# A change to a kernel

A Trainium2 kernel in raw Bass. Each change is traced through the code before it is run; then its result is given, and at the end why.

## The inputs

From the reference program:

~~~python
kernel_name = 'mk_sandwich_d4_jaxref_r8_0198a7'
~~~

The reference program's inputs, by name, type and shape:

~~~text
L0_attn_x: float32 [8, 256, 128]
L0_attn_w_q: float32 [128, 1024]
L0_attn_w_k: float32 [128, 1024]
L0_attn_w_v: float32 [128, 2048]
L0_attn_w_a: float32 [128, 16]
L0_attn_w_b: float32 [128, 16]
L0_attn_w_g: float32 [128, 2048]
L0_attn_w_out: float32 [2048, 128]
L0_attn_A_log: float32 [16]
L0_attn_dt_bias: float32 [16]
L0_attn_conv_q: float32 [1024, 4]
L0_attn_conv_k: float32 [1024, 4]
L0_attn_conv_v: float32 [2048, 4]
L0_attn_norm_w: float32 [128]
L0_ffn_wqkv: float32 [2, 128, 1536]
L0_ffn_q_scale: float32 [2, 64]
L0_ffn_k_scale: float32 [2, 64]
L0_ffn_wo: float32 [2, 512, 128]
L0_ffn_ln_g: float32 [2, 128]
L0_ffn_ln_b: float32 [2, 128]
L0_ffn_w1: float32 [2, 128, 682]
L0_ffn_b1: float32 [2, 682]
L0_ffn_w2: float32 [2, 341, 128]
L0_ffn_b2: float32 [2, 128]
L1_attn_W1_q: float32 [64, 256]
L1_attn_W2_q: float32 [64, 256]
L1_attn_W1_k: float32 [64, 128]
L1_attn_W2_k: float32 [64, 128]
L1_attn_Wv: float32 [128, 128]
L1_attn_bv: float32 [128]
L1_attn_Wo: float32 [128, 128]
L1_attn_bo: float32 [128]
L1_ffn_w1_w: float32 [512, 128]
L1_ffn_w1_s: float32 [512]
L1_ffn_w2_w: float32 [512, 128]
L1_ffn_w2_s: float32 [512]
L1_ffn_h1_w: float32 [512, 512]
L1_ffn_h1_s: float32 [512]
L1_ffn_h2_w: float32 [512, 512]
L1_ffn_h2_s: float32 [512]
L1_ffn_w3_w: float32 [128, 512]
L1_ffn_w3_s: float32 [128]
L2_attn_Wq: float32 [128, 1024]
L2_attn_Wk: float32 [128, 1024]
L2_attn_Wv: float32 [128, 1024]
L2_attn_Wo: float32 [1024, 128]
L2_ffn_gate_W: float32 [128, 8]
L2_ffn_gate_b: float32 [8]
L2_ffn_expert_W: float32 [8, 128, 128]
L2_ffn_expert_b: float32 [8, 128]
L3_attn_ln1_w: float32 [128]
L3_attn_ln1_b: float32 [128]
L3_attn_ln2_w: float32 [128]
L3_attn_ln2_b: float32 [128]
L3_attn_m1_W_in: float32 [512, 128]
L3_attn_m1_conv_w: float32 [256, 4]
L3_attn_m1_conv_b: float32 [256]
L3_attn_m1_W_xp: float32 [136, 256]
L3_attn_m1_W_dt: float32 [256, 8]
L3_attn_m1_dt_b: float32 [256]
L3_attn_m1_A_log: float32 [256, 64]
L3_attn_m1_D: float32 [256]
L3_attn_m1_W_out: float32 [128, 256]
L3_attn_m2_W_in: float32 [512, 128]
L3_attn_m2_conv_w: float32 [256, 4]
L3_attn_m2_conv_b: float32 [256]
L3_attn_m2_W_xp: float32 [136, 256]
L3_attn_m2_W_dt: float32 [256, 8]
L3_attn_m2_dt_b: float32 [256]
L3_attn_m2_A_log: float32 [256, 64]
L3_attn_m2_D: float32 [256]
L3_attn_m2_W_out: float32 [128, 256]
L3_ffn_w_gate: int32 [384, 128]
L3_ffn_w_up: int32 [384, 128]
L3_ffn_w_down: int32 [128, 384]
~~~

## The kernel

This version passes the check below. Parts that the changes do not touch are left out, as marked.

~~~python
from contextlib import ExitStack
import concourse.bass as bass
from concourse import mybir
F32 = mybir.dt.float32
BF16 = mybir.dt.bfloat16
I32 = mybir.dt.int32
ALU = mybir.AluOpType
ACT = mybir.ActivationFunctionType
AXX = mybir.AxisListType.X
P = 128
B, T, D = 8, 256, 128
NT = B * T // P
TPB = T // P
# ... lines 14 to 18 left out
        sb = lambda name, shape, dt=F32: ctx.enter_context(nc.sbuf_tensor(name, shape, dt))
        self.banks = ctx.enter_context(nc.psum_tensor("banks", [P, 8, 512], F32))
        self.bank = [self.banks[:, i, :] for i in range(8)]
        self.X = sb("residual", [P, NT, D])
        self.Y = sb("block_out", [P, NT, D])
        self.HT = sb("norm_featmajor", [P, B, PAD + T])
        self.H = sb("norm", [P, NT, D])
        self.ident = sb("ident", [P, P])
# ... lines 27 to 33 left out
    def sb(self, name, shape, dt=F32):
        return self.ctx.enter_context(self.nc.sbuf_tensor(f"{name}_{self.id}", shape, dt))
# ... lines 36 to 48 left out
def across(ap, n):
    return ap.unsqueeze(1).to_broadcast([ap.shape[0], n, *ap.shape[1:]])
# ... lines 51 to 72 left out
def layer_norm_steps(nc, dve, src, stats, mv, rstd, var_ready, rstd_ready, r, apply):
    HALF = NT // 2
    for half in range(2):
# ... lines 76 to 82 left out
        cols = slice(half * HALF, (half + 1) * HALF)
# ... lines 84 to 88 left out
def normalise(k, add_y=False, make_ht=True, src=None, affine=None, norm=True, meanwhile=None):
# ... lines 90 to 92 left out
    with Part(k) as p:
# ... lines 94 to 97 left out
        H = k.H
# ... lines 99 to 102 left out
        with nc.Block() as block:
# ... lines 104 to 108 left out
            def _(pool):
                nc.gpsimd.memset(half[:], -0.5)
                pool.drain()
                for n in range(2 * rounds):
                    cols = slice(n % 2 * NT // 2, (n % 2 + 1) * NT // 2)
# ... lines 114 to 179 left out
        normalise(k, add_y, meanwhile=weights)
# ... lines 181 to 249 left out
        normalise(k, add_y, meanwhile=weights)
# ... lines 251 to 289 left out
def lay_out_experts(i, d, np):
    E = 8
# ... lines 292 to 297 left out
def ffn_experts(k, add_y):
# ... lines 299 to 301 left out
    with Part(k) as p:
# ... lines 303 to 305 left out
        S, M, W, V = (p.sb(n, [P, NT, E]) for n in ("score", "mask", "weight", "tmp"))
# ... lines 307 to 309 left out
        AT = p.sb("weighted_act", [P, 2, E, D])
# ... lines 311 to 330 left out
        normalise(k, add_y, meanwhile=weights)
# ... lines 332 to 489 left out
def flash_attn(k, add_y):
# ... lines 491 to 493 left out
    HG = 4
    NP = H // HG
    with Part(k) as p:
# ... lines 497 to 504 left out
        PT = p.sb("weighted_keymajor", [P, 2, HG * TPB, P])
        OT = p.sb("heads_out_featmajor", [P, 2, CB, T])
# ... lines 507 to 541 left out
        normalise(k, add_y, meanwhile=weights)
        with nc.Block() as block:
            @block.tensor
            def _(pe):
                pe.wait_ge(loaded, 96)
                def project(b, slot, n, i, o):
                    if i == 0:
                        pe.wait_ge(xb_ready, b + 1)
                    if n < 8:
                        for h in range(2):
                            c = n % 4 * 2 + h
                            mm = nc.tensor.matmul(o[:, h * T:(h + 1) * T], w["qk"[n // 4]][:, c * P:(c + 1) * P], xb[:, slot],
                                                  start=True, stop=True)
                    else:
                        t, h = (n - 8) // 2, (n - 8) % 2
                        mm = nc.tensor.matmul(o, xb[:, slot, t * P:(t + 1) * P], w["v"][:, h * 512:(h + 1) * 512],
# ... lines 558 to 563 left out
                def score(b, slot, j, u):
# ... lines 565 to 568 left out
                    for h in range(HG):
                        c, r = (j * HG + h) // 2, h % 2 * DK
                        mm = nc.tensor.matmul(k.bank[2 * u + h % 2][:, h // 2 * T:(h // 2 + 1) * T],
# ... lines 572 to 574 left out
                def turn(b, slot, j, u):
# ... lines 576 to 579 left out
                    for h in range(HG):
                        for kt in range(TPB):
                            at = h * TPB + kt
                            mm = nc.tensor.transpose(k.bank[4 + at // 4][:, at % 4 * P:(at % 4 + 1) * P],
                                                     SW[:, u, h, kt * P:(kt + 1) * P], k.ident[:])
                    mm.then_inc(turned, 1)
                def last_projection(slot, parts):
                    for n in parts:
                        t, c = n // CB, n % CB
                        mm = nc.tensor.matmul(k.bank[6][:, 256 + t * D:256 + (t + 1) * D], OT[:, slot, c, t * P:(t + 1) * P],
                                              wo[:, c, :], start=c == 0, stop=c == CB - 1)
                    return mm
                def values(b, slot, j, u):
# ... lines 593 to 596 left out
                    for h in range(HG):
                        hd = j * HG + h
                        at = h % 2 * 2 + h // 2
                        for kt in range(TPB):
                            mm = nc.tensor.matmul(k.bank[6][h % 2 * DK:(h % 2 + 1) * DK, h // 2 * P:(h // 2 + 1) * P],
                                                  v2[:, slot, kt, hd * DK:(hd + 1) * DK], PT[:, u, at * TPB + kt, :],
                                                  start=kt == 0, stop=kt == TPB - 1)
                    if u == 1 and j % 2 == 0 and not (isinstance(b, int) and b == 0):
                        mm = last_projection(1 - slot, range(4 * j, 4 * j + 8))
# ... lines 606 to 659 left out
                def out(b, slot, j, u):
                    act.wait_ge(heads, (b * NP + j) * 2 + u + 1)
                    if j == 2 and u == 1 and not (isinstance(b, int) and b == 0):
                        out_block(b - 1)
                    nc.scalar.activation(OT[:, slot, 2 * j:2 * j + 2, u * P:(u + 1) * P],
                                         k.bank[6][:, 0:2 * P].rearrange("p (c t) -> p c t", t=P), ACT.Copy).then_inc(heads_out, 1)
# ... lines 666 to 773 left out
def plucker_attn(k, add_y):
# ... lines 775 to 779 left out
    with Part(k) as p:
# ... lines 781 to 785 left out
        HALF, STEP = H // 2, P + DH
# ... lines 787 to 794 left out
        E = p.sb("probs", [P, 2, 4, T + P])
        rsum = p.sb("rsum", [P // 2, 2, T])
        OT = p.sb("heads_out_featmajor", [P, T])
# ... lines 798 to 801 left out
        ot_ready, final, done = (p.sem(n) for n in ("ot_ready", "final", "done"))
# ... lines 803 to 810 left out
        normalise(k, add_y, meanwhile=weights)
        with nc.Block() as block:
            @block.tensor
            def _(pe):
                pe.wait_ge(loaded, 80)
                def out_of(pe, b, g):
# ... lines 817 to 822 left out
                    for r in range(4):
                        h = 4 * g + r
                        first, last = h % HALF == 0, h % HALF == HALF - 1
# ... lines 826 to 909 left out
            def _(dve):
# ... lines 911 to 946 left out
                def spread(b):
                    if not (isinstance(b, int) and b == 0):
                        dve.wait_ge(heads, b * G)
                    for t in range(TPB):
                        for a in range(2):
                            cols = slice(a * P // 2, (a + 1) * P // 2)
# ... lines 953 to 1068 left out
def window_attention_layer(k, l, add_y):
    nc, H, DK, HALF = k.nc, 8, 64, 32
    CB, HG, NU, W0, W1 = H * DK // P, 4, 2, P, 192
    with Part(k) as p:
# ... lines 1073 to 1083 left out
        E = p.sb("probs", [P, 2, HG, W0 + T])
# ... lines 1085 to 1088 left out
        OT = p.sb("heads_out_featmajor", [P, CB, T])
# ... lines 1090 to 1119 left out
        with nc.Block() as block:
            @block.tensor
            def _(pe):
# ... lines 1123 to 1181 left out
                def turn_out(b, u):
                    pe.wait_ge(q["heads_out"], b * NU + u + 1)
                    for n in range(2 * TPB):
                        c, t = 2 * u + n // TPB, n % TPB
                        i = nc.tensor.transpose(k.bank[7][:, n * P:(n + 1) * P], O[:, t, c * P:(c + 1) * P], k.ident[:])
                    i.then_inc(q["o_turned"], 1)
# ... lines 1188 to 1218 left out
            def _(act):
                def move_v(b):
                    act.wait_ge(q["read_out"], b * TPB + TPB)
                    after(act, "heads", b * NU)
                    nc.scalar.activation(v[:], raw[:, :, 2, :], ACT.Copy).then_inc(q["v_moved"], 1)
                def read_out(b, t):
# ... lines 1225 to 1228 left out
                    nc.scalar.activation(raw[:, t], k.banks[:, 4:7, :], ACT.Copy).then_inc(q["read_out"], 1)
                def copy_turned(b, n):
                    act.wait_ge(q["turned"], b * 4 + n + 1)
                    nc.scalar.activation(qkT[:, n // 2, :, 0:P], k.bank[n].rearrange("p (c t) -> p c t", c=CB),
                                         ACT.Copy).then_inc(q["t_act"], 1)
# ... lines 1234 to 1242 left out
                def copy_probs(b, u):
                    for n in (0, 1):
                        act.wait_ge(q["p_turned"], (b * NU + u) * 3 + n + 1)
                        nc.scalar.activation(ET[:, u, 4 * n:4 * n + 4, :], k.bank[TB + n].rearrange("p (a t) -> p a t", t=P),
                                             ACT.Copy).then_inc(q["pt_act"], 1)
                def copy_out(b, u):
                    act.wait_ge(q["o_turned"], b * NU + u + 1)
                    nc.scalar.activation(OT[:, 2 * u:2 * u + 2, :], k.bank[7].rearrange("p (c t) -> p c t", t=T),
                                         ACT.Copy).then_inc(q["ot_ready"], 1)
# ... lines 1252 to 1271 left out
            def _(pool):
# ... lines 1273 to 1280 left out
                def front(b):
# ... lines 1282 to 1288 left out
                    for t in range(TPB):
                        pool.wait_ge(q["normed"], b * TPB + t + 1)
                        for a in range(2):
                            g.tensor_tensor(qk[:, t, a], qn[:, t, a], across(tab[:, t, a, 0, :], H), ALU.mult).then_inc(q["turned_part"], 1)
# ... lines 1293 to 1296 left out
            def _(dve):
# ... lines 1298 to 1351 left out
                def out(b, u):
                    dve.wait_ge(q["heads"], b * NU + u + 1)
                    vv.reciprocal(rs[:, u], rs[:, u])
                    dve.drain()
                    for t in range(TPB):
                        i = vv.tensor_tensor(O[:, t, u * 256:(u + 1) * 256].rearrange("p (h d) -> p h d", d=DK),
                                             hout[:, t], over(rs[:, u, :, t], DK), ALU.mult)
                    i.then_inc(q["heads_out"], 1)
                def add_y(b):
                    dve.wait_ge(q["final"], b + 1)
                    y = k.Y[:, bass.ds(b * TPB, TPB), :]
                    vv.tensor_tensor(y, k.bank[7][:, 0:TPB * D].rearrange("p (t d) -> p t d", d=D), y, ALU.add).then_inc(q["y_added"], 1)
                    dve.drain()
# ... lines 1365 to 1393 left out
def window_ffn_layer(k, l):
    nc, KB, CH = k.nc, 3, 512
    NCH, bpc = B * T // CH, CH // T
    with Part(k) as p:
# ... lines 1398 to 1409 left out
        with nc.Block() as block:
# ... lines 1411 to 1435 left out
            def _(dve):
                dve.sem_inc(out, 1)
# ... lines 1438 to 1440 left out
                with dve.Fori(0, NCH) as c:
                    for ob in range(KB):
                        dve.wait_ge(gated, c * KB + ob + 1)
                        nc.vector.scalar_tensor_tensor(out=hid[:, ob, :], in0=k.bank[ob], scalar=b1[:, 0, ob:ob + 1],
                                                       in1=gate[:, ob, :], op0=ALU.add, op1=ALU.mult).then_inc(prod, 1)
                    dve.wait_ge(down, c + 1)
                    y = k.Y[:, bass.ds(c * (CH // P), CH // P), :]
                    nc.vector.tensor_tensor(y, k.bank[6].rearrange("p (t d) -> p t d", d=D), y, ALU.add).then_inc(out, 1)
# ... lines 1449 to 1464 left out
    merge = f((row // 32 == col // 32) & (row // 16 % 2 == 1) & (col // 16 % 2 == 0))
    d["l0a_merge"] = merge[:, r // 16 % 2 == 0]
def gated_delta(k, add_y):
    normalise(k, add_y)
    nc, H, DK, DV, HG = k.nc, 16, 64, 128, 4
    NG = H // HG
    NQ = B * NG
    KD, VD = H * DK, H * DV
    TH = NT * H
    LAG, DEPTH, RING, BK, BLOCKS = 2, 4, 4, 16, 8
    with Part(k) as p:
        wq, wk, wv = p.sb("wq", [P, KD]), p.sb("wk", [P, KD]), p.sb("wv", [P, VD])
        wg, wout = p.sb("wg", [P, VD]), p.sb("wout", [P, H, D])
        tri, hide, ident = p.sb("tri", [P, 2, P]), p.sb("hide", [P, P], BF16), p.sb("ident_bf16", [P, P], BF16)
        merge, halves, taps = p.sb("merge", [P, 64]), p.sb("halves", [P, 2]), p.sb("taps", [P, 32, 4])
        expo = p.sb("exponents", [P, 2 * 2 * HG])
        g, nbeta, lam, nlam, dlast = (p.sb(n, [P, TH]) for n in ("g", "minus_beta", "lam", "minus_lam", "decay_to_end"))
        delta_prologue(k, p, dict(wq=wq, wk=wk, wv=wv, wg=wg, wout=wout, tri=tri, hide=hide, ident=ident, merge=merge,
                                  halves=halves, taps=taps, expo=expo, g=g, nbeta=nbeta, lam=lam, nlam=nlam, dlast=dlast))
        qk, v = p.sb("qk", [P, RING, 4, T]), p.sb("v", [P, RING, TPB, HG, DV])
        AT, PT = p.sb("A_turned", [P, RING, TPB, HG, P]), p.sb("QK_turned", [P, RING, TPB, HG, P])
# ... lines 1486 to 1489 left out
        sse, rn = p.sb("norms", [P, RING, TPB, 2 * HG]), p.sb("norm_powers", [P, RING, TPB, 2 * HG])
        snb, sp, rq2 = (p.sb(n, [P, RING, TPB, HG]) for n in ("minus_beta_k", "beta_k", "q_power"))
        Tm, TT = p.sb("inv", [P, 2, TPB, HG, P]), p.sb("inv_turned", [P, 2, TPB, HG, P])
        step4, step5, step6 = (p.sb(f"steps{l}", [P, TPB, HG, P]) for l in (4, 5, 6))
        N, U = p.sb("blocks", [64, BK, BK]), p.sb("blocks_inv", [64, BK, BK])
# ... lines 1495 to 1505 stand in the diff
        def wait(eng, name, n):
            if isinstance(n, int) and n <= 0:
                return
            eng.wait_ge(q[name], n)
        def quads(eng, step, start):
            at = lambda b, hg: (b * NG + hg, b, hg)
            start()
            for s in range(NG):
                step(*[at(0, s - n) if s >= n else None for n in range(DEPTH)])
            with eng.Fori(1, B) as b:
                for s in range(NG):
# ... lines 1517 to 1526 stand in the diff
            @block.sync
            def _(sp_):
                def step(a, x1, x2, x3):
                    if a is not None:
                        qa, b, hg = a
                        wait(sp_, "AP", 2 * qa + 2)
                        for r in range(BLOCKS):
                            rows = slice(r * BK, (r + 1) * BK)
                            sp_.dma_start(blocks[0, r].rearrange("l j i -> j l i"),
                                          AT[rows, hg, :, :, rows].rearrange("j c h i -> j (c h) i")).then_inc(q["passed"], 16)
                        wait(sp_, "passed", 16 * BLOCKS * (qa + 1))
                        wait(sp_, "inverted", qa)
                        sp_.dma_start(N[:], blocks[0].rearrange("r l j i -> (r l) j i")).then_inc(q["there"], 16)
                        wait(sp_, "inverted", qa + 1)
                        wait(sp_, "zeroed", qa + 1)
                        sp_.dma_start(blocks[1].rearrange("r l j i -> (r l) j i"), U[:]).then_inc(q["passing"], 16)
                        wait(sp_, "passing", 16 * (qa + 1))
                        for r in range(BLOCKS):
                            rows = slice(r * BK, (r + 1) * BK)
                            sp_.dma_start(TT[rows, hg % 2, :, :, rows].rearrange("j c h i -> j (c h) i"),
                                          blocks[1, r].rearrange("l j i -> j l i")).then_inc(q["back"], 16)
                quads(sp_, step, lambda: None)
            @block.tensor
            def _(pe):
                mm, tr = nc.tensor.matmul, nc.tensor.transpose
                hd = lambda bank, h: k.bank[bank][:, h * P:(h + 1) * P]
                part = lambda h: slice(h % 2 * 64, h % 2 * 64 + 64)
                def project(a, n):
                    qa, b, hg = a
                    if n < 2:
                        wait(pe, "vtok", 2 * qa - 1 + n)
# ... lines 1558 to 1569 stand in the diff
                    x = k.HT[:, bass.ds(b, 1), PAD:].rearrange("p a t -> p (a t)")
                    for m in range(2):
                        i = mm(k.bank[4 + n % 2][:, m * T:(m + 1) * T], w[:, (first + m) * P:(first + m + 1) * P], x,
                               start=True, stop=True)
                    i.then_inc(q["proj"], 1)
                def decays(a, c):
# ... lines 1576 to 1578 left out
                    mm(k.bank[6 + c], tri[:, 1, :], flat(rD[:, c]), start=True, stop=False)
                    mm(k.bank[6 + c], ident[:], across(hide[:], HG), start=False, stop=True).then_inc(q["Dps"], 1)
# ... lines 1581 to 1594 left out
                def products(a, c):
# ... lines 1596 to 1601 left out
                    pe.sem_inc(q["through_pe"], 1)
                    cols = slice(c * P, (c + 1) * P)
# ... lines 1604 to 1608 left out
                def turn_v(a, c):
                    qa = a[0]
                    wait(pe, "gate", 2 * (qa - LAG) + c + 1)
                    if c == 0:
                        wait(pe, "silu_v", qa + 1)
                        wait(pe, "conv", 4 * qa + 3)
                    else:
                        wait(pe, "conv", 4 * qa + 4)
                    for h in range(HG):
                        i = tr(hd(4 + c, h), vT[:, h, c * P:(c + 1) * P], k.ident[:])
                    i.then_inc(q["vturn"], 1)
                def merge_y(e, l, c):
# ... lines 1621 to 1625 left out
                        wait(pe, "z", 2 * qe)
                    elif l == 1:
                        wait(pe, "T32", qe + 1)
                    else:
# ... lines 1630 to 1638 stand in the diff
                    s = (16, 32, 64)[l]
                    wait(pe, "Ystep", 6 * qe + 2 * l + c + 1)
# ... lines 1641 to 1657 stand in the diff
                def solve(e, c):
                    qe, b, hg = e
                    wait(pe, "TTc", 4 * qe + 2 + c + 1)
                    if c == 0:
                        wait(pe, "vtok", 2 * qe + 1)
                    else:
                        wait(pe, "w1", qe + 1)
                    for h in range(HG):
                        i = mm(hd(c, h), TT[:, hg % 2, c, h, :], v[:, hg, c, h, :], start=True, stop=True)
                    i.then_inc(q["dps"], 1)
                def outputs(e, c):
# ... lines 1669 to 1672 left out
                    for h in range(HG):
                        i = mm(hd(2, h), PT[:, hg, c, h, :], v[:, hg, c, h, :], start=True, stop=True)
                    i.then_inc(q["Ops"], 1)
                def state(e):
                    qe, b, hg = e
                    wait(pe, "wd", qe + 1)
# ... lines 1679 to 1682 left out
                def from_state(e):
                    qe, b, hg = e
                    wait(pe, "S", qe + 1)
                    wait(pe, "TTc", 4 * qe + 4)
                    pe.sem_inc(q["through_pe"], 1)
                    for w in range(2):
                        for h in range(HG):
                            n = h // 2
                            i = mm(k.bank[h % 2 * 3][:, w * 256 + n * P:w * 256 + (n + 1) * P], qk[part(h), hg, 2 - 2 * w + n, P:],
                                   S[part(h), n, :], start=True, stop=True)
                    i.then_inc(q["KSQS"], 1)
                def turn_y(a, e, c):
                    qe = e[0]
                    wait(pe, "y", 2 * qe + c + 1)
                    if c == 0:
                        wait(pe, "gate", 2 * qe + 1)
                        if a is not None:
                            wait(pe, "vtok", 2 * a[0] + 1)
                    elif a is not None:
                        wait(pe, "conv", 4 * a[0] + 1)
# ... lines 1703 to 1722 stand in the diff
                    if x3:
                        turn_y(x1, x3, 0)
                    if x1:
# ... lines 1726 to 1728 left out
                        merge_y(x2, 0, 1)
                        merge_t(x2, 0, 0)
                        merge_t(x2, 0, 1)
# ... lines 1732 to 1739 stand in the diff
                    if x0:
                        project(x0, 1)
                    if x3:
                        turn_y(x0, x3, 1)
                    if x2:
                        merge_t(x2, 1, 0)
                        merge_t(x2, 1, 1)
# ... lines 1747 to 1753 stand in the diff
                        merge_t(x2, 2, 0)
                    if x0:
                        sum_squares(x0)
# ... lines 1757 to 1774 left out
                        project_gate(x0, x2, 1)
                    if x0:
                        turn_v(x0, 0)
# ... lines 1778 to 1783 stand in the diff
                def tap3(a, n):
                    qa, b, hg = a
                    wait(act, "proj", 4 * qa + n + 1)
# ... lines 1787 to 1791 left out
                    act.sem_inc(q["through_act"], 1)
                    first = (hg * 2, 8 + hg * 2, 16 + hg * 4, 18 + hg * 4)[n]
                    for m in range(2):
                        dst = (qk[:, hg, m], qk[:, hg, 2 + m], vT[:, m], vT[:, 2 + m])[n]
                        i = fn(dst, k.bank[4 + n % 2][:, m * T:(m + 1) * T], ACT.Identity, scale=taps[:, first + m, 3:4])
                    i.then_inc(q["tap3"], 1)
                def exp_decay(a, c):
                    qa = a[0]
                    wait(act, "Dps", 2 * qa + c + 1)
                    fn(flat(Dm[:, c]), k.bank[6 + c], ACT.Exp).then_inc(q["Dexp"], 1)
                def silu_qk(a):
                    qa, b, hg = a
                    wait(act, "conv", 4 * qa + 2)
                    wait(act, "ssps", qa)
                    x = qk[:, hg].rearrange("p n t -> p (n t)")
                    fn(x, x, ACT.Silu).then_inc(q["silu_qk"], 1)
                def square_qk(a):
# ... lines 1809 to 1812 left out
                    fn(sq[:].rearrange("p n t -> p (n t)"), x, ACT.Square).then_inc(q["sq"], 1)
                def silu_v(a):
                    wait(act, "conv", 4 * a[0] + 4)
                    x = vT[:].rearrange("p n t -> p (n t)")
                    fn(x, x, ACT.Silu).then_inc(q["silu_v"], 1)
                def copy_k(a):
                    qa, b, hg = a
                    wait(act, "kturn", qa + 1)
                    fn(ktok[:, hg].rearrange("p n t -> p (n t)"), k.bank[7][:, 0:2 * P], ACT.Copy).then_inc(q["ktok"], 1)
                def copy_v(a, c):
                    qa, b, hg = a
                    wait(act, "vturn", 2 * qa + c + 1)
                    wait(act, "rn", qa + 1)
                    act.sem_inc(q["through_act"], 1)
                    for h in range(HG):
                        i = fn(v[:, hg, c, h, :], k.bank[4 + c][:, h * P:(h + 1) * P], ACT.Identity,
                               scale=rn[:, hg, c, HG + h:HG + h + 1])
                    i.then_inc(q["vtok"], 1)
# ... lines 1831 to 1838 stand in the diff
                    wait(act, "y", 2 * (qe - 1) + c + 1)
                    fn(flat(gate[:, c]), k.bank[4 + c], ACT.Silu).then_inc(q["gate"], 1)
                def scale_z(e, c):
# ... lines 1842 to 1844 left out
                    act.sem_inc(q["through_act"], 1)
                    for h in range(HG):
                        i = fn(v[:, hg, c, h, :], k.bank[c][:, h * P:(h + 1) * P], ACT.Identity, scale=sp[:, hg, c, h:h + 1])
                    i.then_inc(q["z"], 1)
                def copy_o(e):
                    qe, b, hg = e
                    wait(act, "Ops", 2 * qe + 1)
                    wait(act, "wd", qe + 1)
                    act.sem_inc(q["through_act"], 1)
                    fn(flat(v[:, hg, 0]), k.bank[2], ACT.Copy)
                    wait(act, "osum", 2 * qe)
                    fn(flat(sqo[:]), k.bank[2], ACT.Square).then_inc(q["O0"], 1)
                def square_o(e):
# ... lines 1858 to 1860 left out
                    fn(flat(sqo[:]), flat(v[:, hg, 1]), ACT.Square).then_inc(q["Osq"], 1)
# ... lines 1862 to 1868 left out
                def copy_y(e, c):
                    qe = e[0]
                    wait(act, "yTps", 2 * qe + c + 1)
                    fn(flat(yT[:, c]), k.bank[4], ACT.Copy).then_inc(q["yT"], 1)
# ... lines 1873 to 1913 left out
            def _(pool):
                tt = nc.gpsimd.tensor_tensor
                def alone():
                    pool.sem_inc(q["through_pool"], 1)
                def col(x, e, c):
                    return x[:, bass.ds(e[1] * (TPB * H) + e[2] * HG + c * H, HG)]
                def mask_g(a):
                    qa = a[0]
                    for c in range(TPB):
                        wait(pool, "Dps", 2 * (qa - 1) + c + 1)
                        alone()
                        tt(rD[:, c], across(tri[:, 0, :], HG), over(col(g, a, c), P), ALU.mult).then_inc(q["rD"], 1)
                def zero(a):
# ... lines 1927 to 1929 left out
                    nc.gpsimd.memset(TT[:, hg % 2], 0.0).then_inc(q["zeroed"], 1)
                def invert(a):
                    qa = a[0]
                    wait(pool, "there", 16 * (qa + 1))
                    wait(pool, "back", 16 * BLOCKS * qa)
# ... lines 1935 to 1946 left out
                    i.then_inc(q["inverted"], 1)
                def norm_powers(a):
# ... lines 1949 to 1951 left out
                    tt(rn[:, hg].rearrange("p c h -> p (c h)"), sse[:, hg].rearrange("p c h -> p (c h)"), expo[:],
                       ALU.pow).then_inc(q["rn"], 1)
                def weigh(e):
# ... lines 1955 to 1958 left out
                    tt(wd[:], v[:, hg, 0], over(col(dlast, e, 0), DV), ALU.mult).then_inc(q["wd"], 1)
                def gate_y(e, c):
# ... lines 1961 to 1970 left out
                    tt(v[:, hg, c], v[:, hg, c], gate[:, c], ALU.mult).then_inc(q["y"], 1)
                def step(x0, x1, x2, x3):
                    if x0:
                        mask_g(x0)
                    if x3:
                        weigh(x3)
                    if x1:
                        norm_powers(x1)
                    if x3:
                        gate_y(x3, 0)
                    if x1:
                        zero(x1)
                    if x3:
                        gate_y(x3, 1)
                    if x1:
                        invert(x1)
                quads(pool, step, lambda: pool.wait_ge(q["ready"], 2))
            @block.vector
            def _(dve):
# ... lines 1990 to 2001 stand in the diff
                    return x[:, bass.ds(e[1] * (TPB * H) + (e[2] * HG + c * H + h), 1)]
                def load_x(a):
                    qa, b, hg = a
                    wait(dve, "gps", 2 * (qa - LAG))
                    dve.sem_inc(q["through_dve"], 1)
                    vv.tensor_copy(xb[:], k.HT[:, bass.ds(b, 1), PAD:].rearrange("p a t -> p (a t)")).then_inc(q["xb"], 1)
                def conv(a, n):
                    qa, b, hg = a
                    wait(dve, "tap3", 4 * qa + n + 1)
                    first = (hg * 2, 8 + hg * 2, 16 + hg * 4, 18 + hg * 4)[n]
                    for j in (2, 1, 0):
                        back = 3 - j
                        for m in range(2):
                            dst = (qk[:, hg, m], qk[:, hg, 2 + m], vT[:, m], vT[:, 2 + m])[n]
                            i = stt(out=dst[:, back:], in0=k.bank[4 + n % 2][:, m * T:(m + 1) * T - back],
                                    scalar=taps[:, first + m, j:j + 1], in1=dst[:, back:], op0=ALU.mult, op1=ALU.add)
                        if j:
                            dve.drain()
                    i.then_inc(q["conv"], 1)
# ... lines 2021 to 2027 left out
                def turn_16(e):
                    qe, b, hg = e
                    wait(dve, "back", 16 * BLOCKS * (qe + 1))
                    wait(dve, "Yps", 6 * (qe - 1))
                    dve.sem_inc(q["through_dve"], 1)
                    vv.memset(Tm[32:64, hg % 2, :, :, 0:32], 0.0)
                    turn_blocks(e, "T16")
                def step_4(e, c):
                    qe = e[0]
                    wait(dve, "Yps", 6 * qe + c + 1)
                    tt(even(step4[:, c], 16), packed(c, 16), across(merge[:].rearrange("p (n s) -> p n s", s=16), HG),
                       ALU.mult).then_inc(q["Ystep"], 1)
                def add_4(e, c):
                    qe, b, hg = e
                    wait(dve, "TTps", 6 * qe + c + 1)
                    t = odd(TT[:, hg % 2, c], 16)
                    tt(t, packed(2 + c, 16), t, ALU.add).then_inc(q["TT4"], 1)
# ... lines 2045 to 2052 stand in the diff
                    vv.transpose(Tm[32:64, hg % 2, :, :, 0:32].rearrange("p c h t -> p (c h) t"),
                                 TT[0:32, hg % 2, :, :, 32:64].rearrange("p c h t -> p (c h) t")).then_inc(q["T64"], 1)
                def step_6(e, c):
                    wait(dve, "Yps", 6 * e[0] + 4 + c + 1)
                    vv.tensor_copy(step6[64:128, c, :, 0:64], packed(c, 64)[64:128, :, 0, :]).then_inc(q["Ystep"], 1)
                def norms(a):
# ... lines 2059 to 2066 left out
                    for c in range(TPB):
                        nb = nbeta[:, bass.ds(b * (TPB * H) + hg * HG + c * H, HG)]
                        tt(snb[:, hg, c], sp[:, hg, c], nb, ALU.mult)
# ... lines 2070 to 2072 left out
                def mask_products(a, c):
# ... lines 2074 to 2077 left out
                    dve.sem_inc(q["through_dve"], 1)
# ... lines 2079 to 2086 left out
                def subtract_memory(e):
                    qe, b, hg = e
                    wait(dve, "KSQS", qe + 1)
                    wait(dve, "vtok", 2 * qe + 2)
                    dve.sem_inc(q["through_dve"], 1)
                    for h in range(HG):
                        ks = k.bank[h % 2 * 3][:, h // 2 * P:(h // 2 + 1) * P]
                        i = stt(out=v[:, hg, 1, h, :], in0=ks, scalar=col(nlam, e, 1, h), in1=v[:, hg, 1, h, :],
                                op0=ALU.mult, op1=ALU.add)
                    i.then_inc(q["w1"], 1)
                def add_o(e):
                    qe, b, hg = e
                    wait(dve, "Ops", 2 * qe + 2)
                    dve.sem_inc(q["through_dve"], 1)
# ... lines 2101 to 2104 left out
                    tt(v[:, hg, 1], k.bank[2].rearrange("p (h t) -> p h t", h=HG), v[:, hg, 1], ALU.add).then_inc(q["O1"], 1)
                def sum_o(e, c):
                    qe, b, hg = e
                    wait(dve, "O0" if c == 0 else "Osq", qe + 1)
                    vv.tensor_reduce(os_[:, c], sqo[:], AXX, ALU.add)
                    dve.drain()
# ... lines 2111 to 2122 stand in the diff
                    if x2:
                        step_4(x2, 0)
                    if x3:
                        sum_o(x3, 1)
                    if x2:
                        step_4(x2, 1)
                        add_4(x2, 0)
# ... lines 2130 to 2137 stand in the diff
                        step_5(x2, 0)
                        step_5(x2, 1)
                    if x0:
                        conv(x0, 1)
                    if x2:
                        turn_64(x2)
                        step_6(x2, 0)
                    if x0:
# ... lines 2146 to 2152 stand in the diff
                        conv(x0, 3)
                        mask_products(x0, 0)
                    if x2:
                        subtract_memory(x2)
                        sum_o(x2, 0)
                    if x0:
                        mask_products(x0, 1)
                    if x1:
                        turn_16(x1)
# ... lines 2162 to 2167 stand in the diff
    with Part(k) as own:
        z, e, u, l, r = (own.sb(n, [P, NT, H]) for n in ("z", "e", "u", "l", "r"))
        hide, nw = own.sb("hide_f32", [P, P]), own.sb("norm_w", [P, 1])
        names = ("small", "rest", "ab", "z", "exped", "u", "logged", "alog", "g", "cum", "lam")
# ... lines 2172 to 2174 left out
        with nc.Block() as block:
            @block.sync
            def _(sp):
# ... lines 2178 to 2182 left out
                for n in ("wq", "wk", "wv", "wg", "wout", "merge", "halves", "taps", "expo"):
# ... lines 2184 to 2212 left out
            def _(dve):
# ... lines 2214 to 2216 left out
                v.tensor_tensor(z[:], ab[:, :, 0:H], across(al[:, 1, :], NT), ALU.add).then_inc(q["z"], 1)
# ... lines 2218 to 2238 left out
                v.tensor_copy(m["ident"][:], k.ident[:])
# ... lines 2240 to 2242 left out
def lay_out_mamba(i, d, np):
    E, N, R = 2 * D, 64, D // 16
# ... lines 2245 to 2269 left out
        normalise(k, add_y, meanwhile=weights)
# ... lines 2271 to 2279 left out
def add_norm_to_input(k, p, affine):
# ... lines 2281 to 2284 left out
    with nc.Block() as block:
        @block.gpsimd
        def _(pool):
            nc.gpsimd.memset(half[:], -0.5)
            pool.drain()
            for n in range(2):
                cols = slice(n * NT // 2, (n + 1) * NT // 2)
                pool.wait_ge(var_ready, n + 1)
                nc.gpsimd.tensor_tensor(rstd[:, cols], rstd[:, cols], half[:, cols], ALU.pow).then_inc(rstd_ready, 1)
# ... lines 2294 to 2306 left out
SCH = 512
# ... lines 2308 to 2322 left out
    m["wout"] = p.sb("w_out", [P, SE, D])
    return m
def mamba_inputs(k, m, mem):
# ... lines 2326 to 2328 left out
    with Part(k) as p:
# ... lines 2330 to 2339 left out
        with nc.Block() as block:
# ... lines 2341 to 2374 left out
            def _(act):
                act.wait_ge(q["loaded"], 112)
                for blk in (0, 1):
                    if blk == 1:
                        act.wait_ge(q["conved"], 1)
                    for c in range(SNC):
                        act.wait_ge(q["proj"], blk * 4 + c + 1)
                        nc.scalar.activation(xsrc[:, 2 * c:2 * c + 2, :], k.bank[blk * 4 + c].rearrange("p (b t) -> p b t", b=2),
                                             ACT.Copy).then_inc(q["xp_out"], 1)
# ... lines 2384 to 2402 left out
            def _(dve):
# ... lines 2404 to 2424 left out
                for c in range(SNC):
                    cols = slice(c * SCH, (c + 1) * SCH)
# ... lines 2427 to 2445 left out
                    v.tensor_copy(dtlo[:, cols], k.bank[c % 2 * 4 + 3][0:R, :]).then_inc(q["bc_read"], 1)
# ... lines 2447 to 2469 left out
def mamba_scan(k, m, mem):
# ... lines 2471 to 2473 left out
    with Part(k) as p:
# ... lines 2475 to 2500 left out
        with nc.Block() as block:
            @block.tensor
            def _(pe):
                pe.wait_ge(q["zeroed"], 1)
                def row(c, n, part, which, bank, ready):
                    cols = bass.ds(c * SCH, SCH)
# ... lines 2507 to 2545 left out
            def _(act):
# ... lines 2547 to 2550 left out
                def decay(c, n, s):
                    act.wait_ge(q["scanned"], c * SN + n + 3)
                    act.sem_inc(q["through_act"], 1)
# ... lines 2554 to 2589 left out
                    pool.sem_inc(q["through_pool"], 1)
# ... lines 2591 to 2597 left out
                    pool.sem_inc(q["through_pool"], 1)
# ... lines 2599 to 2684 left out
        normalise(k, add_y=True, make_ht=False)
# ... lines 2686 to 2719 left out
~~~

## The check

Each version is built for the chip and then run in the instruction-level simulator with its race detector on. The run must end, and the outputs must be finite and agree with the reference within bounds. A version can fail by a data race, a semaphore race, a deadlock, NaN or inf, wrong values, a read of memory that it has not written, or a refusal by the build. The simulator fills memory that was never written with NaN and refuses most reads of bytes that still belong to an earlier tile.

## Change 1, to the kernel above

~~~diff
--- before.py
+++ after.py
@@ -1495,11 +1495,12 @@
         tmp = p.sb("block_products", [64, BK, BK])
         wd, S = p.sb("weighted", [P, HG, DV]), p.sb("state", [P, 2, DV])
         gate, yT = p.sb("gate", [P, TPB, HG, DV]), p.sb("y_featmajor", [P, TPB, HG, P])
+        acc = p.sb("batch_out_featmajor", [P, T])
         sqo, os_, of = p.sb("out_squares", [P, HG, DV]), p.sb("out_norms", [P, TPB, HG]), p.sb("out_factors", [P, TPB, HG])
         names = ("ready", "proj", "Dps", "Yps", "TTps", "ssps", "kturn", "gps", "dps", "Ops", "Sps", "KSQS", "kkq", "vturn", "yTps",
                  "fin", "tap3", "Dexp", "silu_qk", "sq", "silu_v", "gate", "TTc", "z", "S", "vtok", "ktok", "yT", "Osq", "O0",
                  "xb", "conv", "T16", "Ystep", "TT4", "T32", "T64", "ss", "sp", "AP", "w1", "O1", "osum", "done", "rD", "zeroed",
-                 "inverted", "passed", "passing", "rn", "wd", "y", "there", "back", "through_pe", "through_pool", "through_act", "through_dve")
+                 "inverted", "passed", "passing", "rn", "wd", "y", "yturn", "yout", "there", "back", "through_pe", "through_pool", "through_act", "through_dve")
         q = {n: p.sem(n) for n in names}
         flat = lambda a: a.rearrange("p h t -> p (h t)")
         blocks = nc.dram_tensor("delta_blocks", (2, BLOCKS, TPB * HG, BK, BK), F32).ap()
@@ -1517,10 +1518,15 @@
                     step(*[at(b, s - n) if s >= n else at(b - 1, s - n + NG) for n in range(DEPTH)])
             for s in range(DEPTH - 1):
                 step(*[at(B - 1, NG + s - n) if n > s else None for n in range(DEPTH)])
+        def first(x):
+            return isinstance(x[1], int) and x[1] == 0
         def even(a, s):
             return a.rearrange("p h (n two s) -> p h n two s", two=2, s=s)[:, :, :, 0, :]
         def odd(a, s):
             return a.rearrange("p h (n two s) -> p h n two s", two=2, s=s)[:, :, :, 1, :]
+        def halves_of(a, s):
+            a = a.rearrange("p (n two s) -> p n two s", two=2, s=s)
+            return a[:, :, 0, :], a[:, :, 1, :]
         def packed(bank, s):
             return k.bank[bank][:, 0:HG * 64].rearrange("p (h n s) -> p h n s", h=HG, s=s)
         with nc.Block() as block:
@@ -1558,12 +1564,13 @@
                     if n == 0:
                         wait(pe, "yT", 2 * (qa - LAG - 1) + 1)
                     elif n == 1:
-                        wait(pe, "done", 2 * (qa - LAG - 1) + 1)
+                        if hg == NG - 1:
+                            wait(pe, "yout", b)
                     elif n == 2:
                         wait(pe, "yT", 2 * (qa - LAG))
                         wait(pe, "conv", 4 * qa + 1)
                     else:
-                        wait(pe, "done", 2 * (qa - LAG))
+                        wait(pe, "done", qa - LAG)
                         wait(pe, "conv", 4 * qa + 2)
                     pe.sem_inc(q["through_pe"], 1)
                     w, first = ((wq, hg * 2), (wk, hg * 2), (wv, hg * 4), (wv, hg * 4 + 2))[n]
@@ -1630,9 +1637,16 @@
                         wait(pe, "T64", qe + 1)
                     pe.sem_inc(q["through_pe"], 1)
                     for h in range(HG):
-                        i = mm(k.bank[c][:, h * 64:(h + 1) * 64].rearrange("p (n s) -> p n s", s=s), AT[:, hg, c, h, :],
-                               Tm[:, hg % 2, c, h, :].rearrange("p (n two s) -> p n two s", two=2, s=s)[:, :, 0, :],
-                               start=True, stop=True)
+                        cols = slice(h * 64, (h + 1) * 64)
+                        t = Tm[:, hg % 2, c, h, :]
+                        if l == 0:
+                            i = mm(k.bank[c][:, cols].rearrange("p (n s) -> p n s", s=s), AT[:, hg, c, h, :], halves_of(t, s)[0],
+                                   start=True, stop=True)
+                        elif l == 1:
+                            i = mm(k.bank[c][0:64, cols].rearrange("p (n s) -> p n s", s=s), halves_of(AT[:, hg, c, h, :], s)[1],
+                                   halves_of(t, s)[0], start=True, stop=True)
+                        else:
+                            i = mm(k.bank[c][64:128, cols], AT[0:64, hg, c, h, 64:], t[0:64, 0:64], start=True, stop=True)
                     i.then_inc(q["Yps"], 1)
                 def merge_t(e, l, c):
                     qe, b, hg = e
@@ -1641,17 +1655,26 @@
                     if l == 2:
                         wait(pe, "TTc", 4 * qe + c + 1)
                     for h in range(HG):
-                        i = mm(k.bank[2 + c][:, h * 64:(h + 1) * 64].rearrange("p (n s) -> p n s", s=s),
-                               (step4, step5, step6)[l][:, c, h, :],
-                               TT[:, hg % 2, c, h, :].rearrange("p (n two s) -> p n two s", two=2, s=s)[:, :, 1, :],
-                               start=True, stop=True)
+                        cols = slice(h * 64, (h + 1) * 64)
+                        t = TT[:, hg % 2, c, h, :]
+                        if l == 0:
+                            i = mm(k.bank[2 + c][:, cols].rearrange("p (n s) -> p n s", s=s), step4[:, c, h, :], halves_of(t, s)[1],
+                                   start=True, stop=True)
+                        elif l == 1:
+                            i = mm(k.bank[2 + c][0:64, cols].rearrange("p (n s) -> p n s", s=s), halves_of(step5[:, c, h, :], s)[0],
+                                   halves_of(t, s)[1], start=True, stop=True)
+                        else:
+                            i = mm(k.bank[2 + c][0:64, cols], step6[64:, c, h, 0:64], t[64:, 64:], start=True, stop=True)
                     i.then_inc(q["TTps"], 1)
                 def project_gate(a, e, c):
                     qe, b, hg = e
                     if a is not None:
                         wait(pe, "conv", 4 * a[0] + 3 + c)
                     else:
-                        wait(pe, "yT" if c == 0 else "done", 2 * qe)
+                        if c == 0:
+                            wait(pe, "yT", 2 * qe)
+                        else:
+                            wait(pe, "done", qe)
                     wait(pe, "xb", b + 1)
                     pe.sem_inc(q["through_pe"], 1)
                     mm(k.bank[4 + c], xb[:, c * P:(c + 1) * P], wg[:, hg * 512:(hg + 1) * 512], start=True, stop=True).then_inc(q["gps"], 1)
@@ -1703,20 +1726,26 @@
                     for h in range(HG):
                         i = tr(hd(4, h), v[:, e[2], c, h, :], k.ident[:])
                     i.then_inc(q["yTps"], 1)
-                def out(a, e, c):
+                def out(a, x1, e):
                     qe, b, hg = e
-                    wait(pe, "yT", 2 * qe + c + 1)
-                    if c == 0:
+                    wait(pe, "yT", 2 * qe + 2)
+                    if a is not None:
+                        wait(pe, "conv", 4 * a[0] + 2)
+                    else:
                         wait(pe, "gate", 2 * qe + 2)
-                        if a is not None:
-                            wait(pe, "vtok", 2 * a[0] + 2)
-                    else:
-                        wait(pe, "done", 2 * qe + 1)
-                        if a is not None:
-                            wait(pe, "conv", 4 * a[0] + 2)
+                        if x1 is not None:
+                            wait(pe, "vtok", 2 * x1[0] + 2)
                     for h in range(HG):
-                        i = mm(k.bank[5][:, 0:D], yT[:, c, h, :], wout[:, hg * HG + h, :], start=h == 0, stop=h == HG - 1)
+                        i = mm(k.bank[5][:, 0:T].rearrange("p (c t) -> p c t", c=TPB), wout[:, hg * HG + h, :], yT[:, :, h, :],
+                               start=h == 0, stop=h == HG - 1)
                     i.then_inc(q["fin"], 1)
+                def turn_out(x1, b):
+                    wait(pe, "done", (b + 1) * NG)
+                    if x1 is not None:
+                        wait(pe, "vtok", 2 * x1[0] + 2)
+                    for t in range(TPB):
+                        i = tr(k.bank[5][:, t * P:(t + 1) * P], acc[:, t * P:(t + 1) * P], k.ident[:])
+                    i.then_inc(q["yturn"], 1)
                 def step(x0, x1, x2, x3):
                     if x0:
                         decays(x0, 0)
@@ -1732,8 +1761,8 @@
                     if x0:
                         project(x0, 0)
                         decays(x0, 1)
-                    if x3:
-                        out(x1, x3, 0)
+                    if x3 and x3[2] == 0 and not first(x3):
+                        turn_out(x1, x3[1] - 1)
                     if x2:
                         merge_y(x2, 1, 0)
                         merge_y(x2, 1, 1)
@@ -1747,7 +1776,7 @@
                     if x0:
                         project(x0, 2)
                     if x3:
-                        out(x0, x3, 1)
+                        out(x0, x1, x3)
                     if x2:
                         merge_y(x2, 2, 0)
                         merge_y(x2, 2, 1)
@@ -1778,6 +1807,7 @@
                     if x2:
                         outputs(x2, 1)
                 quads(pe, step, lambda: pe.wait_ge(q["ready"], 2))
+                turn_out(None, B - 1)
             @block.scalar
             def _(act):
                 fn = nc.scalar.activation
@@ -1831,8 +1861,13 @@
                 def copy_t(e, l, c):
                     qe, b, hg = e
                     wait(act, "TTps", 6 * qe + 2 * l + c + 1)
-                    s = (16, 32, 64)[l]
-                    fn(odd(TT[:, hg % 2, c], s), packed(2 + c, s), ACT.Copy).then_inc(q["TTc"], 1)
+                    if l == 1:
+                        t = packed(2 + c, 32)
+                        fn(TT[0:32, hg % 2, c, :, 32:64], t[0:32, :, 0, :], ACT.Copy)
+                        i = fn(TT[64:96, hg % 2, c, :, 96:128], t[32:64, :, 1, :], ACT.Copy)
+                    else:
+                        i = fn(TT[0:64, hg % 2, c, :, 64:128], packed(2 + c, 64)[0:64, :, 0, :], ACT.Copy)
+                    i.then_inc(q["TTc"], 1)
                 def silu_gate(e, c):
                     qe = e[0]
                     wait(act, "gps", 2 * qe + c + 1)
@@ -1990,12 +2025,10 @@
                 vv = nc.vector
                 tt, stt = vv.tensor_tensor, vv.scalar_tensor_tensor
                 def start():
-                    vv.memset(k.Y[:], 0.0)
                     vv.memset(Tm[:], 0.0)
                     vv.memset(step4[:], 0.0)
                     vv.memset(tmp[:], 0.0)
-                    for s in (step5, step6):
-                        vv.tensor_copy(s[:].rearrange("p c h t -> p (c h) t"), across(k.ident[:], TPB * HG))
+                    vv.memset(step5[:], 0.0)
                     dve.drain()
                     vv.engine_nop().then_inc(q["ready"], 2)
                 def col(x, e, c, h):
@@ -2045,8 +2078,8 @@
                 def step_5(e, c):
                     wait(dve, "Yps", 6 * e[0] + 2 + c + 1)
                     y = packed(c, 32)
-                    vv.tensor_copy(step5[32:64, c, :, 0:32], y[32:64, :, 0, :])
-                    vv.tensor_copy(step5[96:128, c, :, 64:96], y[96:128, :, 1, :]).then_inc(q["Ystep"], 1)
+                    vv.tensor_copy(step5[32:64, c, :, 0:32], y[0:32, :, 0, :])
+                    vv.tensor_copy(step5[96:128, c, :, 64:96], y[32:64, :, 1, :]).then_inc(q["Ystep"], 1)
                 def turn_64(e):
                     qe, b, hg = e
                     wait(dve, "TTc", 4 * qe + 2)
@@ -2111,12 +2144,19 @@
                     tt(os_[:, c], os_[:, c], rq2[:, hg, c], ALU.mult)
                     dve.drain()
                     vv.tensor_scalar_add(os_[:, c], os_[:, c], 1e-5).then_inc(q["osum"], 1)
-                def add_y(e, c):
+                def add_y(e):
                     qe, b, hg = e
-                    wait(dve, "fin", 2 * qe + c + 1)
+                    wait(dve, "fin", qe + 1)
+                    y = k.bank[5][:, 0:T]
+                    if hg == 0:
+                        i = vv.tensor_copy(acc[:], y)
+                    else:
+                        i = tt(acc[:], y, acc[:], ALU.add)
+                    i.then_inc(q["done"], 1)
+                def copy_out(b):
+                    wait(dve, "yturn", b + 1)
                     dve.sem_inc(q["through_dve"], 1)
-                    y = k.Y[:, bass.ds(b * TPB + c, 1), :].rearrange("p a d -> p (a d)")
-                    tt(y, k.bank[5][:, 0:D], y, ALU.add).then_inc(q["done"], 1)
+                    vv.tensor_copy(k.Y[:, bass.ds(b * TPB, TPB), :].rearrange("p a d -> p (a d)"), k.bank[5][:, 0:T]).then_inc(q["yout"], 1)
                 def step(x0, x1, x2, x3):
                     if x0 and x0[2] == LAG:
                         load_x(x0)
@@ -2130,8 +2170,8 @@
                         add_4(x2, 1)
                         dve.drain()
                         turn_blocks(x2, "T32")
-                    if x3:
-                        add_y(x3, 0)
+                    if x3 and x3[2] == 0 and not first(x3):
+                        copy_out(x3[1] - 1)
                     if x0:
                         conv(x0, 0)
                     if x2:
@@ -2146,7 +2186,7 @@
                         conv(x0, 2)
                         norms(x0)
                     if x3:
-                        add_y(x3, 1)
+                        add_y(x3)
                     if x2:
                         step_6(x2, 1)
                     if x0:
@@ -2162,6 +2202,7 @@
                     if x2:
                         add_o(x2)
                 quads(dve, step, start)
+                copy_out(B - 1)
 def delta_prologue(k, p, m):
     nc, H, TH = k.nc, 16, NT * 16
     wab, al = p.sb("wab", [P, 2 * H]), p.sb("alog_dtbias", [P, 2, H])
~~~

### Trace

1. The diff, in order.
 - Allocation: adds `acc` [P, T] and the semaphores `yturn` and `yout`.
 - Helpers: adds `first` and `halves_of`.
 - `project`: n=1 waits `yout` only at hg == 3. n=3 waits `done` at qa-2.
 - `merge_y` and `merge_t`: levels 1 and 2 use 64 output partitions of banks c and 2+c.
 - `project_gate`: the `done` count becomes qe.
 - `out`: runs once per quad into bank 5 [:, 0:256], feature-major.
 - `turn_out`: new, transposes `acc` into bank 5.
 - PE `step`: `out(x1, x3, 0)` is removed from before the level-1 merges, and one `out(x0, x1, x3)` runs after `turn_y(x0, x3, 1)`.
 - `copy_t`: writes partial blocks of `TT`.
 - DVE: the memset of `k.Y` and the identities in `step5` and `step6` go. `step_5` rows, `add_y` and `copy_out` change.

2. Level 1 merge. `halves_of(AT, 32)[1]` selects columns 32:64 and 96:128, so M = 64. Bank rows 0:32 hold old rows 32:64, and rows 32:64 hold old rows 96:128. `step_5` copies `y[0:32, :, 0, :]` to `step5[32:64]` and `y[32:64, :, 1, :]` to `step5[96:128]`, which matches. `merge_t` takes columns 0:32 and 64:96 of `step5`. `copy_t` puts rows 0:32 into `TT[0:32, .., 32:64]` and rows 32:64 into `TT[64:96, .., 96:128]`. The rest of `step5` is zeroed in `start`, before `ready`.

3. Level 2 merge. Is any byte of `step6` read unwritten? `merge_t` reads `step6[64:, c, h, 0:64]`, and `step_6` writes exactly `step6[64:128, c, :, 0:64]` first. K=64 starts at row 0 or 64, and the outputs start at partition 64 or 0; these are legal tile positions. `Tm[64:, 0:64]` is zero after the initial memset, so the shorter contraction drops only zeros.

4. Output arithmetic. `out` gives [D, (c t)] from `wout[:, hg*HG+h, :]` and `yT[:, :, h, :]`, 256 columns in one bank. `add_y` copies at hg 0 and adds at 1 to 3. `turn_out` transposes each 128-column half, and `copy_out` fills `k.Y` tiles 2b and 2b+1. Each batch is copied: b-1 inside the loop at s=3, and batch 7 after `quads`. The lost `k.Y` memset is therefore covered.

5. Counts. `done` now rises by 1 per quad. At x0=qa, `add_y` of qa-3 brings it to qa-2, the `project` n=3 wait. `turn_out` for batch b-1 waits 4b, reached after quad 4b-1. At s=3 of batch b, `project(x0, 1)` has hg=3 and waits `yout` b. `copy_out(b-1)` brings it to b. At b=0 the count is an integer zero and is skipped, matching `first`.

6. Bank 5 ownership. `turn_out` waits `vtok` 2·x1+2, so `copy_v` has left the bank. `out` with x0 present waits `conv` 4a+2. With x0 absent it waits `gate` 2qe+2 and, where x1 exists, its `vtok`. `project_gate` without x0 waits `done` qe, which is x3's add. The last `turn_out(None, 7)` waits `done` 32. No collision appears on bank 5.

7. `acc` is written by DVE only and read by `turn_out`. The next batch's first copy into `acc` follows `copy_out`, which waits `yturn`. The WAR closes.

8. The removed `out(x1, x3, 0)` also carried `wait(pe, "yT", 2 * qe + c + 1)` with c=0, between `turn_y(.., 0)` and `turn_y(.., 1)`. Both `turn_y` calls write `hd(4, h)`, bank 4, and `copy_y(e, 0)` reads `k.bank[4]` on ACT before `then_inc(q["yT"], 1)`. What now keeps the second transpose off a bank still being read?

9. Steady trip, x0=qa and e=qa-3: `project(x0, 0)` sits between them and waits `yT` 2(qa-3)+1 = 2qe+1. `turn_y` c=1 also waits `conv` 4a+1. The steady loop closes.

10. Drain trips: x0 is None, so `project(x0, 0)` is absent. In `turn_y` c=1 the branch `elif a is not None` is skipped, and only `wait(pe, "y", 2 * qe + 2)` remains. Last drain step, s=2: x0, x1 and x2 are None, x3 is quad 31 with hg=3. PE issues `turn_y(None, x3, 0)`, skips `turn_out` because hg is 3, then issues `turn_y(None, x3, 1)`. Before, `out` waited `yT` 63 between them; now `yT` 64 is first waited for in `out`, after the second transpose.

11. Could `y` = 64 imply `yT` = 63? Pool's `gate_y(e, 1)` multiplies `v[:, hg, 1]` by `gate[:, 1]`, neither produced by `copy_y`. Some of its wait lines are left out, but its visible operands need nothing from bank 4. `y` 64 can come while ACT is still waiting for `yTps` 63 or reading the bank. PE order covers only PE's own writes.

12. The PSUM page of the Trainium skill says that a TensorE write and a ScalarE read on one bank and quadrant are not arbitrated, and collide. Here the same bytes are also overwritten, a WAR with no semaphore between.

13. Weighing: the merges, the counts and bank 5 hold, and no cyclic wait appeared. The uncovered pair is `copy_y(e, 0)` reading bank 4 against `turn_y(None, e, 1)` writing it in the drain steps. It is unordered on every build, whatever the timing, unless an unseen line orders it. The forecast is a report from the race detector on bank 4 near the end of this layer.

Verdict before the run: it fails with a data race (chance of passing: 8 in 100).

### Result

The version was refused by the build.

~~~text
AssertionError: matmul: the stationary operand (lhsT) lowers to [[4096, 128], [64, 2], [1, 32]], which must be a [K, M] pattern with exactly one free dimension (got 3 dims including the partition dim); slice or rearrange lhsT so its free dims merge (the compiler back end: "RHS AP can only have one free dimension")
  line 1809, in _: quads(pe, step, lambda: pe.wait_ge(q["ready"], 2))
  line 1515, in quads: step(*[at(0, s - n) if s >= n else None for n in range(DEPTH)])
  line 1767, in step: merge_y(x2, 1, 0)
  line 1646, in merge_y: i = mm(k.bank[c][0:64, cols].rearrange("p (n s) -> p n s", s=s), halves_of(AT[:, hg, c, h, :], s)[1],
~~~

## Trying a fix

The message rejects the stationary operand of level-1 `merge_y`: [[4096, 128], [64, 2], [1, 32]] is 128 partitions followed by two free dims. `halves_of(AT[:, hg, c, h, :], s)[1]` with s=32 picks columns 32:64 and 96:128, two runs 64 apart that cannot merge. The level-1 line of `merge_t` makes the same slip with `halves_of(step5[:, c, h, :], s)[0]`. Each needs contiguous 32-column stationaries. Since `step_5` and `copy_t` read only block n in rows 32n:32n+32, two 32-by-32 outputs per head supply all that is read and keep the narrow layout. Apart from the message, the gap of trace steps 8 to 11 is real in the printed code: with `a` None, `turn_y` c=1 needs `yT` 2·qe+1 before overwriting bank 4.

~~~diff
--- before.py
+++ after.py
@@ -1644,6 +1644,8 @@
                                    start=True, stop=True)
                         elif l == 1:
-                            i = mm(k.bank[c][0:64, cols].rearrange("p (n s) -> p n s", s=s), halves_of(AT[:, hg, c, h, :], s)[1],
-                                   halves_of(t, s)[0], start=True, stop=True)
+                            for n in range(2):
+                                i = mm(k.bank[c][n * s:(n + 1) * s, h * 64 + n * s:h * 64 + (n + 1) * s],
+                                       AT[:, hg, c, h, (2 * n + 1) * s:(2 * n + 2) * s], t[:, 2 * n * s:(2 * n + 1) * s],
+                                       start=True, stop=True)
                         else:
                             i = mm(k.bank[c][64:128, cols], AT[0:64, hg, c, h, 64:], t[0:64, 0:64], start=True, stop=True)
@@ -1662,6 +1664,8 @@
                                    start=True, stop=True)
                         elif l == 1:
-                            i = mm(k.bank[2 + c][0:64, cols].rearrange("p (n s) -> p n s", s=s), halves_of(step5[:, c, h, :], s)[0],
-                                   halves_of(t, s)[1], start=True, stop=True)
+                            for n in range(2):
+                                i = mm(k.bank[2 + c][n * s:(n + 1) * s, h * 64 + n * s:h * 64 + (n + 1) * s],
+                                       step5[:, c, h, 2 * n * s:(2 * n + 1) * s], t[:, (2 * n + 1) * s:(2 * n + 2) * s],
+                                       start=True, stop=True)
                         else:
                             i = mm(k.bank[2 + c][0:64, cols], step6[64:, c, h, 0:64], t[64:, 64:], start=True, stop=True)
@@ -1724,4 +1728,6 @@
                     elif a is not None:
                         wait(pe, "conv", 4 * a[0] + 1)
+                    else:
+                        wait(pe, "yT", 2 * qe + 1)
                     for h in range(HG):
                         i = tr(hd(4, h), v[:, e[2], c, h, :], k.ident[:])
~~~

Every level-1 stationary now has one free dimension of 32 columns, and the outputs start at partitions 0 and 32 with all 128 rows contracted. The increment stays on the last matmul, so `Yps` and `TTps` keep their counts. The added `yT` wait cannot close a cycle: `copy_y(e, 0)` needs only the transpose already issued, and the old `out` waited there too. Left-out lines could still hide an ordering fault that the refusal masked, which is the main risk. Chance of passing: 77 in 100.

The patched version passed the check.

The run confirms that the build accepts the 32-column stationaries and that the outputs agree; the patched version was not run on a chip. The patch cures the fault and keeps the narrow layout, giving up one matmul per head for two. "Each needs contiguous 32-column stationaries" is too strict: one free dimension suffices. No run tested the `yT` wait alone, and its need rests on left-out lines: those of `step` before `turn_y(x0, x3, 1)`, or those of `gate_y` and of the ACT order, could already order the pair.

## Why change 1 failed

The rule comes from the message: a stationary operand must be a `[K, M]` pattern with exactly one free dimension. Before the change the level-1 products met it, because lhsT was the whole row `AT[:, hg, c, h, :]` in `merge_y` and the whole row of `step5` in `merge_t`. The strided halves stood only in the moving operand, and the output was a split view of 64 contiguous columns.

On a chip. The build refuses this version, so no program exists and nothing reaches a chip.

The trace in hindsight. Step 2 went wrong. It says "`halves_of(AT, 32)[1]` selects columns 32:64 and 96:128, so M = 64" and then follows only where the rows land. It counted M and took for granted that any 64 columns can be stationary. Comparing that operand with the removed lhsT `AT[:, hg, c, h, :]` would have exposed the new shape. Step 3 checked tile positions for level 2 only, and step 13's "the merges ... hold" repeats the error.

The second fault, in steps 8 to 12, is a likely race. The build stopped first, so the detector never judged it. The patched version orders that pair, but since no run had the new matmuls without the `yT` wait, the pass does not show that the race was there.

To carry over. When a change slices the stationary operand of a matmul, write out its step and count pairs after the partition dimension and check that they merge into one. A strided-block view that served in the moving operand does not show that lhsT may have it.
